# A change to a kernel

A Trainium2 kernel in raw Bass. Each change is traced through the code before it is run; then its result is given, and at the end why.

## The inputs

From the reference program:

~~~python
kernel_name = 'mk_seq_preln_d1_jaxref_r4_848234'
_drawn_inputs = setup_inputs
def setup_inputs(seed: int=0):
    np.random.seed(seed)
    _w = jnp.asarray
    def _L0_attn_setup():
        import jax, jax.numpy as jnp
        import numpy as np
        N_EMBD = 256
        N_HEAD = 16
        HEAD_DIM = N_EMBD // N_HEAD
        LATENT_DIM = N_EMBD // 2
        B, T = (4, 512)
        key = jax.random.key(seed)
        ks = jax.random.split(key, 5)
        def init(k, fan_in, fan_out):
            bound = 1.0 / np.sqrt(fan_in)
            return jax.random.uniform(k, (fan_in, fan_out), jnp.float32, -bound, bound)
        return {'x': jax.random.normal(ks[0], (B, T, N_EMBD), jnp.float32), 'Wc_down': init(ks[1], N_EMBD, LATENT_DIM), 'Wq_up': init(ks[2], LATENT_DIM, N_EMBD), 'Wkv_up': init(ks[3], LATENT_DIM, 2 * HEAD_DIM), 'Wc_proj': init(ks[4], N_EMBD, N_EMBD)}
    _L0_attn_in = _L0_attn_setup()
    def _L0_ffn_setup():
        import jax, jax.numpy as jnp
        import numpy as np
        B, S, N_EMBD = (4, 1024, 256)
        HIDDEN = 4 * N_EMBD
        M_BITS_FC = 3
        M_BITS_PROJ = 3
        BLOCK_K = 32
        def block_quant(v, m_bits, bk):
            *lead, K = v.shape
            vb = v.reshape(*lead, K // bk, bk)
            amax = jnp.max(jnp.abs(vb), axis=-1, keepdims=True)
            tiny = jnp.asarray(2.0 ** (-126), v.dtype)
            e = jnp.floor(jnp.log2(jnp.maximum(amax, tiny)))
            scale = jnp.exp2(e - m_bits)
            q = jnp.round(vb / scale) * scale
            q = vb + jax.lax.stop_gradient(q - vb)
            return q.reshape(v.shape)
        def lowprec_linear(x, w, b, m_bits, bk):
            xq = block_quant(x, m_bits, bk)
            wq = block_quant(w, m_bits, bk)
            return jnp.einsum('bsk,nk->bsn', xq, wq) + b
        key = jax.random.key(seed)
        k0, k1, k2 = jax.random.split(key, 3)
        x = jax.random.normal(k0, (B, S, N_EMBD), jnp.float32)
        w_fc = jax.random.normal(k1, (HIDDEN, N_EMBD), jnp.float32) * (1.0 / np.sqrt(N_EMBD))
        b_fc = jnp.zeros((HIDDEN,), jnp.float32)
        w_proj = jax.random.normal(k2, (N_EMBD, HIDDEN), jnp.float32) * (1.0 / np.sqrt(HIDDEN))
        b_proj = jnp.zeros((N_EMBD,), jnp.float32)
        return {'x': x, 'w_fc': w_fc, 'b_fc': b_fc, 'w_proj': w_proj, 'b_proj': b_proj}
    _L0_ffn_in = _L0_ffn_setup()
    _d = {'L0_attn_x': _L0_attn_in['x'], 'L0_attn_Wc_down': _L0_attn_in['Wc_down'], 'L0_attn_Wq_up': _L0_attn_in['Wq_up'], 'L0_attn_Wkv_up': _L0_attn_in['Wkv_up'], 'L0_attn_Wc_proj': _L0_attn_in['Wc_proj'], 'L0_ffn_w_fc': _L0_ffn_in['w_fc'], 'L0_ffn_b_fc': _L0_ffn_in['b_fc'], 'L0_ffn_w_proj': _L0_ffn_in['w_proj'], 'L0_ffn_b_proj': _L0_ffn_in['b_proj']}
    _x0 = _d['L0_attn_x']
    _d['L0_attn_x'] = jax.random.normal(jax.random.fold_in(jax.random.key(seed), 1), (8, 1024, 256), dtype=_x0.dtype)
    del _x0
    return _d
def setup_inputs(seed=0):
    import zlib
    import numpy as np
    out = dict(_drawn_inputs(seed))
    spreads = {'L0_ffn_b_fc': (0.0, 0.1), 'L0_ffn_b_proj': (0.0, 0.1)}
    factors = {}
    for name, (base, spread) in spreads.items():
        noise = np.random.default_rng([zlib.crc32(name.encode()), seed]).standard_normal(out[name].shape)
        drawn = base * np.exp(spread * noise) if base else spread * noise
        out[name] = jnp.asarray(drawn.astype(out[name].dtype))
    for name, factor in factors.items():
        out[name] = (out[name] * factor).astype(out[name].dtype)
    return out
~~~

## The kernel

This version passes the check below. Parts that the changes do not touch are left out, as marked.

~~~python
from contextlib import ExitStack
import concourse.bass as bass
from concourse import mybir
F32 = mybir.dt.float32
BF16 = mybir.dt.bfloat16
I32 = mybir.dt.int32
ALU = mybir.AluOpType
ACT = mybir.ActivationFunctionType
AX = mybir.AxisListType
P = 128
B, T, C = 8, 1024, 256
H, D = 16, 16
F = 1024
NT = T // P
CHUNK = 512
NCH = T // CHUNK
KC = C // P
KF = F // P
BLK = 32
MBITS = 3
GROUP = 4
NG = H // GROUP
SCALE = 1.0 / float(D) ** 0.5
EPS = 1e-5
SAFE_SCORE = 80.0
SAFE_PRODUCT = 0.95 * SAFE_SCORE / (D * SCALE)
PAIRS = [(0, 0), (0, 1), (1, 0), (0, 2), (1, 1), (2, 0)]
# ... lines 28 to 33 stand in the diff
P_SLOTS = 5
FREE = 1
LAG = 3
def attention_tiles():
    tiles, units = [], []
    for g in range(NG):
        for c in range(NCH):
            for kb in range((c + 1) * CHUNK // P):
                q0 = max(kb * P, c * CHUNK)
# ... lines 43 to 47 left out
                units.append(dict(g=g, c=c, kb=kb, first=kb == 0, last=kb == (c + 1) * CHUNK // P - 1,
                                  tiles=[n for n, t in enumerate(tiles) if t["unit"] == len(units)]))
    return tiles, units
TILES, UNITS = attention_tiles()
NTILE, NUNIT = len(TILES), len(UNITS)
DIAGS = [n for n, t in enumerate(TILES) if t["diag"]]
NYACC = NG * NCH
PV_AT = [u["tiles"][-1] + LAG for u in UNITS]
# ... lines 56 to 73 stand in the diff
def at(table, slot):
    return [k for k, v in table.items() if v == slot]
def wait(eng, sem, value):
    if isinstance(value, int) and value <= 0:
        return
    eng.wait_ge(sem, value)
def hold(eng, sem, tick, value):
    wait(eng, sem, value)
    eng.sem_inc(tick, 1)
def block_kernel(nc, x, wc_down, wq_up, wkv_up, wc_proj, w_fc, b_fc, w_proj, b_proj, out):
    ctx = ExitStack()
    with ctx:
        def sb(name, shape, dt):
            return ctx.enter_context(nc.sbuf_tensor(name, shape, dt))
        def psum(name, shape, dt=F32):
            return ctx.enter_context(nc.psum_tensor(name, shape, dt))
        def sem(name):
            return ctx.enter_context(nc.semaphore(name))
        ident_f = sb("ident_f", [P, P], F32)
# ... lines 93 to 99 stand in the diff
        wq = sb("wq", [P, H * D], F32)
        wkv = sb("wkv", [P, 2 * D], F32)
        wc = sb("wc", [P, KC, C], F32)
        w_fc_t = sb("w_fc_t", [P, KC, F], BF16)
        w_proj_t = sb("w_proj_t", [P, KF, C], BF16)
        xa = sb("xa", [P, NT, C], F32)
        stats = sb("stats", [P, NT, 6], F32)
        mv = sb("mv", [P, NT, 2], F32)
        rstd = sb("rstd", [P, NT], F32)
        xn_t = sb("xn_t", [P, KC, CHUNK], F32)
        lat_t = sb("lat_t", [P, CHUNK], F32)
        qs = sb("qs", [P, KC, 3, T], BF16)
        q_rest = sb("q_rest", [P, KC, CHUNK], F32)
        ks = sb("ks", [D, 3, T], BF16)
# ... lines 114 to 129 stand in the diff
        rstd2 = sb("rstd2", [P, NT], F32)
        xn2 = sb("xn2", [P, NT, C], F32)
        xq = sb("xq", [P, NT, C], BF16)
        xq_t = sb("xq_t", [P, KC, T], BF16)
        x_exp = sb("x_exp", [P, 2, T // BLK], F32)
        h = sb("h", [P, NT, F], F32)
        hq = sb("hq", [P, 2, F], BF16)
# ... lines 137 to 145 left out
        pj = psum("pj", [P, CHUNK])
        fd = psum("fd", [P, CHUNK])
        fd_b = fd[:, :].bitcast(BF16)
        score_b = [score[:, s, :].bitcast(BF16) for s in range(2)]
        w_in = sem("w_in"); ffw_in = sem("ffw_in"); bias_in = sem("bias_in"); bias3_in = sem("bias3_in")
        pool_const = sem("pool_const"); const_ready = sem("const_ready"); ones_ready = sem("ones_ready")
# ... lines 152 to 162 stand in the diff
        ffn1_mm = sem("ffn1_mm"); gelu_done = sem("gelu_done"); hq_done = sem("hq_done"); out_done = sem("out_done")
        rm_mm = sem("rm_mm"); rm_read = sem("rm_read"); rm_max = sem("rm_max"); rm_split = sem("rm_split")
        rm_tr = sem("rm_tr"); rm_rows = sem("rm_rows"); rm_in = sem("rm_in")
# ... lines 166 to 182 stand in the diff
            return exps.unsqueeze(2).broadcast_to([P, exps.shape[1], BLK])
        def p_view(t, slot):
            n = len(t["heads"])
            return probs[:, slot, 0:n * t["step"]].rearrange("p (n w) -> p n w", n=n)[:, :, 0:t["w"]]
# ... lines 187 to 190 left out
        def run(eng, step):
# ... lines 192 to 196 left out
            step(B, False, False, True)
        @block.sync
        def _(sp):
            sp.sem_inc(out_done, FREE)
            sp.dma_start(xa[:, :, :], x_v[0]).then_inc(x_in, 16)
            sp.dma_start(wd[:, :, :], wc_down.rearrange("(k p) n -> p k n", p=P)).then_inc(w_in, 16)
# ... lines 203 to 239 stand in the diff
                    flag = sp.value_load(safe[0:1, 0:1], min_val=0, max_val=1)
                    with sp.If(flag > 0):
                        sp.sem_inc(rm_in, RM_IN)
# ... lines 243 to 280 stand in the diff
            gp = nc.gpsimd
            gp.memset(ident_f[:, :], 0.0).then_inc(pool_const, 1)
            gp.memset(ident_b[:, :], 0.0).then_inc(pool_const, 1)
            gp.memset(future[:, :], 0.0).then_inc(pool_const, 1)
            gp.memset(ones3[:, :], 0.0).then_inc(pool_const, 1)
            gp.memset(neg_half[:, :], -0.5)
# ... lines 287 to 289 left out
            gp.memset(bias3[:, :], 0.0).then_inc(pool_const, 1)
# ... lines 291 to 296 left out
            gp.memset(ones3[0:3, :], 1.0).then_inc(const_ready, 1)
            def mask(b, n):
                t = TILES[n]
                hold(pool, exp_done, pool_tick, b * NTILE + n + 1)
                v = p_view(t, n % P_SLOTS)[:, :, 0:P]
                gp.affine_select(out=v, in_=v, compare_op=ALU.is_ge, fill=0.0, base=0,
                                 pattern=[[0, len(t["heads"])], [1, P]], channel_multiplier=-1).then_inc(mask_done, 1)
            def inverse_deviation(mv_, rstd_, mv_sem, rstd_sem, c):
                hold(pool, mv_sem, pool_tick, c * NT + NT)
# ... lines 306 to 355 stand in the diff
            run(pool, step)
        @block.scalar
        def _(act):
            def exp_tile(b, n, slot):
                t = TILES[n]
                wait(act, s_mm, b * NTILE + n + 1)
                before = n - P_SLOTS
                unit = TILES[before]["unit"] - NUNIT * (before < 0)
                wait(act, pv_done, b * NUNIT + unit + 1)
                nc.scalar.activation(p_view(t, n % P_SLOTS), score_view(t, slot), ACT.Exp, scale=SCALE).then_inc(exp_done, 1)
            def gelu_tile(a, j, slot):
# ... lines 367 to 373 stand in the diff
                        exp_tile(b, n, pos % 2)
                    else:
                        gelu_tile(b - 1, n, pos % 2)
            run(act, step)
        @block.vector
        def _(dve):
            v = nc.vector
            def exponents(exps, src, done, count):
                v.tensor_reduce(exps, src, AX.X, ALU.max, apply_absolute_value=True).then_inc(done, 1)
                wait(dve, done, count + 1)
                bits = exps.bitcast(I32)
                v.tensor_scalar(bits, bits, EXP_MASK, HALF_BIT, op0=ALU.bitwise_and, op1=ALU.bitwise_or).then_inc(done, 1)
                wait(dve, done, count + 2)
                v.scalar_tensor_tensor(src, bcast(exps), ROUND, src, op0=ALU.mult, op1=ALU.add).then_inc(done, 1)
            def quantise(dst, exps, src, done, count):
                exponents(exps, src, done, count)
                wait(dve, done, count + 3)
                v.scalar_tensor_tensor(dst, bcast(exps), -ROUND, src, op0=ALU.mult, op1=ALU.add).then_inc(done, 1)
            def blocks(ap):
                return ap.rearrange("p (n k) -> p n k", k=BLK)
# ... lines 394 to 413 stand in the diff
                        unit = b * NRM + qb * H + hh
                        dve.wait_ge(rm_max, unit + FREE)
                        dve.wait_ge(rm_mm, unit + 1)
                        if qb:
# ... lines 418 to 426 left out
                v.tensor_tensor(nm_rest[:, :, :], neg_max[:, :, :], nm_parts[:, :, 0, :], op=ALU.subtract).then_inc(rm_split, 1)
# ... lines 428 to 430 left out
                v.tensor_tensor(nm_rest[:, :, :], nm_rest[:, :, :], nm_parts[:, :, 1, :], op=ALU.subtract).then_inc(rm_split, 1)
# ... lines 432 to 434 left out
                v.tensor_copy(nm_t[:, :], score_b[1][0:3 * H, 0:T]).then_inc(rm_rows, 1)
            def no_row_maxima(b):
                dve.sem_inc(rm_read, NRM)
# ... lines 438 to 447 stand in the diff
                if kind == "T":
                    v.tensor_copy(xn_t[:, piece[2], :], pj[:, :]).then_inc(pj_read, 1)
                elif kind == "LAT":
# ... lines 451 to 466 stand in the diff
                                  pj[:, 0:4 * D].rearrange("p (j d) -> p j d", d=D)).then_inc(pj_read, 1)
                else:
                    v.tensor_reduce(bound[0:1, 0:2], pj[0:1, 0:2 * P].rearrange("a (n p) -> a n p", n=2), AX.X,
                                    ALU.max).then_inc(pj_read, 1)
                    wait(dve, pj_read, c * N_PROJECT + N_PROJECT)
                    v.tensor_tensor(bound[0:1, 2:3], bound[0:1, 0:1], bound[0:1, 1:2], op=ALU.mult).then_inc(flag_done, 1)
                    wait(dve, flag_done, 3 * c + 1)
                    v.tensor_scalar(bound[0:1, 3:4], bound[0:1, 2:3], SAFE_PRODUCT, None, op0=ALU.is_le).then_inc(flag_done, 1)
                    wait(dve, flag_done, 3 * c + 2)
                    v.tensor_copy(safe[0:1, 0:1], bound[0:1, 3:4]).then_inc(flag_done, 1)
            def feed_piece(a, piece):
                wait(dve, fd_mm, a * N_FEED + FEED.index(piece) + 1)
                kind, n = piece
# ... lines 480 to 497 left out
            def quantise_x(a, u):
                wait(dve, xn2_done, a * NT + 4 * u + 4)
                half = slice(4 * u, 4 * u + 4)
                quantise(blocks(xq[:, half, :].rearrange("p j c -> p (j c)")), x_exp[:, u, :],
                         blocks(xn2[:, half, :].rearrange("p j c -> p (j c)")), xq_done, a * 8 + 4 * u)
            def quantise_h(a, j):
                wait(dve, gelu_done, a * NT + j + 1)
                if j >= 2:
                    wait(dve, fd_mm, a * N_FEED + FEED.index(("HT", j - 2)) + 1)
                quantise(blocks(hq[:, j % 2, :]), h_exp[:, j % 2, :], blocks(h[:, j, :]), hq_done, (a * NT + j) * 4 + FREE)
            def copy_y(b, n):
# ... lines 509 to 520 stand in the diff
                    v.bn_stats(stats[:, j, :], xa[:, j, :]).then_inc(ln1_stats, 1)
                if i == NT // 2 - 1:
                    hold(dve, ln1_stats, dve_tick, c * NT + NT)
# ... lines 524 to 533 stand in the diff
                    wait(dve, s_mm, b * NTILE)
                    v.tensor_copy(k_rows[0:MAXROW, :], k_next[:, :]).then_inc(k_ready, 1)
                    hold(dve, flag_done, dve_tick, 3 * b + 3)
# ... lines 537 to 541 left out
                for s in range(NTILE):
                    if attend and s == LAG:
                        wait(dve, pv_done, b * NUNIT)
                        wait(dve, pj_read, (b + 1) * N_PROJECT)
                        v.tensor_copy(v_ones[:, :, 0:D], v_next[:, :, :]).then_inc(v_ready, 1)
                    if project:
                        for piece in at(PROJECT_AT, s):
# ... lines 549 to 559 stand in the diff
                            quantise_h(b - 1, QUANT_H_AT.index(s))
                    for n, u in enumerate(UNITS):
                        if attend and u["last"] and PV_AT[n] == s:
                            copy_y(b, n)
                        if feed and u["last"] and PV_AT[n] - NTILE == s:
                            copy_y(b - 1, n)
                    for m in range(KC):
                        if attend and RECIP_AT[m] == s:
                            reciprocals(b, m)
                        if feed and RECIP_AT[m] - NTILE == s:
                            reciprocals(b - 1, m)
            run(dve, step)
        @block.tensor
# ... lines 573 to 597 stand in the diff
                    with pe.Fori(0, H) as hh:
                        pe.wait_ge(rm_read, b * NRM + qb * H + hh + FREE)
                        nk = qb * P + P
                        for k0 in range(0, nk, CHUNK):
                            k1 = min(nk, k0 + CHUNK)
                            last = mm(score[:, 0, k0:k1], q_rows[0:MAXROW, hh, qb * P:qb * P + P],
                                      k_rows[0:MAXROW, k0:k1], start=True, stop=True)
                        last.then_inc(rm_mm, 1)
                hold(pe, rm_split, pe_tick, 5 * b + 5)
                for qb in range(NT):
                    last = transpose(score_b[1][0:3 * H, qb * P:qb * P + P],
                                     nm_parts[:, qb, :, :].rearrange("p s h -> p (s h)"), ident_b[:, :])
                last.then_inc(rm_tr, 1)
                wait(pe, rm_rows, b + 1)
# ... lines 612 to 625 stand in the diff
                if kind == "S":
                    wait(pe, exp_done, b * NTILE + n + 1)
                else:
                    wait(pe, gelu_done, b * NT - NT + n + 1)
            def products(b, n):
                u = UNITS[n]
                e = u["g"] * NCH + u["c"]
                wait(pe, exp_done, b * NTILE + u["tiles"][-1] + 1)
                masks = sum(d <= u["tiles"][-1] for d in DIAGS)
                if TILES[u["tiles"][-1]]["diag"]:
# ... lines 636 to 640 left out
                for i in u["tiles"]:
                    t = TILES[i]
                    q = t["q0"] - t["c"] * CHUNK
                    for k, j in enumerate(t["heads"]):
                        last = mm(yacc[32 * j:32 * j + 32, e % 2, q:q + t["w"]], v_ones[:, u["kb"], :],
                                  p_view(t, i % P_SLOTS)[:, k, :], start=u["first"], stop=u["last"])
                last.then_inc(pv_done, 1)
            def project_piece(c, piece):
                idx = c * N_PROJECT + PROJECT.index(piece)
                wait(pe, pj_read, idx)
                kind = piece[0]
                if kind == "T":
                    _, u, k = piece
                    wait(pe, xn_done, c * NT + 4 * u + 4)
                    for i in range(4):
                        last = transpose(pj[:, i * P:i * P + P], xa[:, 4 * u + i, k * P:k * P + P], ident_f[:, :])
                elif kind == "LAT":
                    for k in range(KC):
                        last = mm(pj[:, :], wd[:, k, :], xn_t[:, k, :], start=k == 0, stop=k == KC - 1)
                elif kind == "Q":
                    last = mm(pj[:, :], wq[:, piece[2] * P:piece[2] * P + P], lat_t[:, :], start=True, stop=True)
                elif kind == "K":
                    last = mm(pj[0:D, :], wkv[:, 0:D], lat_t[:, :], start=True, stop=True)
                elif kind == "V":
                    for i in range(4):
                        last = mm(pj[:, i * D:i * D + D], lat_t[:, i * P:i * P + P], wkv[:, D:2 * D], start=True, stop=True)
# ... lines 667 to 671 left out
            def feed_piece(a, piece):
# ... lines 673 to 681 left out
                elif kind == "XT":
                    wait(pe, xq_done, a * 8 + 4 * n + 4)
                    for k in range(KC):
                        for i in range(4):
                            last = transpose(fd_b[:, k * CHUNK + i * P:k * CHUNK + i * P + P],
                                             xq[:, 4 * n + i, k * P:k * P + P], ident_b[:, :])
                elif kind == "HT":
                    wait(pe, hq_done, (a * NT + n) * 4 + 4 + FREE)
                    for k in range(KF):
                        last = transpose(fd_b[:, k * P:k * P + P], hq[:, n % 2, k * P:k * P + P], ident_b[:, :])
                else:
                    mm(fd[:, 0:C], ones3[:, :], bias3[:, F:F + C], start=True, stop=False)
                    for k in range(KF):
                        last = mm(fd[:, 0:C], hq_t[:, n % 2, k, :], w_proj_t[:, k, :], start=False, stop=k == KF - 1)
                last.then_inc(fd_mm, 1)
            def hidden(b, j, slot, user):
# ... lines 698 to 700 left out
                for half in range(2):
                    o = score[:, slot, half * CHUNK:(half + 1) * CHUNK]
                    cols = slice(half * CHUNK, (half + 1) * CHUNK)
                    mm(o, ones3[:, :], bias3[:, cols], start=True, stop=False)
                    for k in range(KC):
                        last = mm(o, xq_t[:, k, j * P:j * P + P], w_fc_t[:, k, cols], start=False, stop=k == KC - 1)
                last.then_inc(ffn1_mm, 1)
            def step(b, project, attend, feed):
# ... lines 709 to 717 left out
                users = [("S", NTILE - 2 - NTILE), ("S", NTILE - 1 - NTILE)] + order
                pos = {x: i for i, x in enumerate(order)}
                for s in range(NTILE):
                    if attend:
                        i = pos["S", s]
                        scores(b, s, i % 2, users[i])
# ... lines 724 to 729 stand in the diff
                        if s == FFN1_AT:
                            for j in range(NT):
                                i = pos["G", j]
                                hidden(b, j, i % 2, users[i])
                    for n in range(NUNIT):
                        if attend and PV_AT[n] == s:
# ... lines 736 to 756 left out
~~~

## The check

Each version is built for the chip and then run in the instruction-level simulator with its race detector on. The run must end, and the outputs must be finite and agree with the reference within bounds. A version can fail by a data race, a semaphore race, a deadlock, NaN or inf, wrong values, a read of memory that it has not written, or a refusal by the build. The simulator fills memory that was never written with NaN and refuses most reads of bytes that still belong to an earlier tile. The race detector takes semaphore waits and drains, with what follows from them, as order. Queue order serves between TensorE's matmuls and transposes, except in the row-tile case below; on another engine it does not order a compute instruction's write after an earlier compute instruction's read, whatever the distance. It also counts as data races, when nothing orders them, two engines on one PSUM bank and 32-partition quadrant, reads included; two matmuls from different row tiles of one tiling mode into one bank and quadrant; and two Pool instructions in which different Q7 cores both read or both write the same 16 partitions, the cores being counted from each operand's start partition. A wait on an engine's compute instruction covers its earlier compute instructions. Most reads of SBUF or PSUM bytes last written under another tensor's name are refused, padding included.

## Change 1, to the kernel above

~~~diff
--- before.py
+++ after.py
@@ -28,6 +28,7 @@
 NP_ = len(PAIRS)
 MAXROW = NP_ * D
 KROWS = MAXROW + 3
+PART3 = 2 * D
 EXP_MASK = 0x7F800000
 HALF_BIT = 0x00400000
 ROUND = float(2 ** (23 - MBITS))
@@ -56,18 +57,22 @@
 Y_AT = [PV_AT[n] for n, u in enumerate(UNITS) if u["last"]]
 PROJECT = [("T", 0, 0), ("T", 0, 1), ("LAT", 0), ("Q", 0, 0), ("Q", 0, 1), ("K", 0), ("V", 0),
            ("T", 1, 0), ("T", 1, 1), ("LAT", 1), ("Q", 1, 0), ("Q", 1, 1), ("K", 1), ("V", 1), ("FLAG",)]
-PROJECT_AT = dict(zip(PROJECT, [14, 15, 17, 19, 20, 23, 24, 31, 33, 36, 39, 42, 45, 48, 58]))
+PROJECT_AT = dict(zip(PROJECT, [12, 13, 15, 18, 20, 22, 24, 31, 33, 36, 39, 42, 45, 48, 53]))
 FEED = [("PROJ", t) for t in range(NT // 2)] + [("XT", u) for u in range(2)]
 FEED += [x for j in range(NT) for x in (("HT", j), ("F2", j))]
-FEED_AT = dict(zip(FEED, [8, 9, 10, 11, 21, 22] + [x for j in range(NT) for x in (30 + 6 * j, 33 + 6 * j)]))
-FFN1_AT = 25
-QUANT_X_AT = [18, 19]
-QUANT_H_AT = [27 + 6 * j for j in range(NT)]
+FEED_AT = dict(zip(FEED, [15, 16, 17, 18, 25, 26] + [x for j in range(NT) for x in (34 + 6 * j, 37 + 6 * j)]))
+FFN1_AT = 28
+QUANT_X_AT = [22, 23]
+QUANT_H_AT = [29 + 6 * j for j in range(NT)]
 LN1_AT = [4, 5, 6, 7]
-NORM1_AT = [8, 9, 10, 11]
-NORM2_AT = [13, 14, 15, 16]
-RECIP_AT = [Y_AT[3] + 3, Y_AT[7] + 3]
-AMAX_AT = 53
+RSTD1_AT, NORM1_AT = 8, [10, 11]
+AMAX_AT = 50
+RSTD2_AT, NORM2_AT = 19, [20, 21]
+RECIP_AT = [Y_AT[3] + 5, Y_AT[7] + 5]
+SCALE_AT = [Y_AT[3] + 11, Y_AT[7] + 11]
+WEIGHT_QUANT_AT = [9, 12]
+WEIGHTS = [(w, i) for w in ("fc", "proj") for i in range(2)]
+WEIGHTS_AT = dict(zip(WEIGHTS, [18, 21, 24, 27]))
 N_PROJECT, N_FEED = len(PROJECT), len(FEED)
 def ring(attend, feed):
     return [x for n in range(NTILE) for x in [("S", n)] * attend + [("G", j) for j in range(NT) if n == FFN1_AT] * feed]
@@ -93,7 +98,7 @@
         ident_b = sb("ident_b", [P, P], BF16)
         future = sb("future", [P, P], F32)
         neg_half = sb("neg_half", [P, NT], F32)
-        zero_rows = sb("zero_rows", [3, T], BF16)
+        zero_rows = sb("zero_rows", [D, T], BF16)
         ones3 = sb("ones3", [P, P], BF16)
         bias3 = sb("bias3", [P, F + C], BF16)
         wd = sb("wd", [P, KC, P], F32)
@@ -114,16 +119,19 @@
         k_rest = sb("k_rest", [D, CHUNK], F32)
         k_next = sb("k_next", [MAXROW, T], BF16)
         v_next = sb("v_next", [P, NT, D], F32)
+        amax_q = sb("amax_q", [P, KC * NCH], F32)
+        amax_k = sb("amax_k", [D, NCH], F32)
         amax = sb("amax", [P, 2], F32)
         bound = sb("bound", [1, 4], F32)
         safe = sb("safe", [1, 1], I32)
-        q_rows = sb("q_rows", [KROWS, H, T], BF16)
+        q_rows = sb("q_rows", [MAXROW + D, H, T], BF16)
         k_rows = sb("k_rows", [KROWS, T], BF16)
         v_ones = sb("v_ones", [P, NT, 2 * D], F32)
         probs = sb("probs", [P, P_SLOTS, 2 * CHUNK], F32)
         y_raw = sb("y_raw", [P, 2, T], F32)
         y_t = sb("y_t", [P, KC, T], F32)
         den = sb("den", [P, KC, T], F32)
+        den_dense = sb("den_dense", [P, KC, 8 * T // P], F32)
         x1 = sb("x1", [P, NT, C], F32)
         stats2 = sb("stats2", [P, NT, 6], F32)
         mv2 = sb("mv2", [P, NT, 2], F32)
@@ -152,11 +160,12 @@
         wquant = sem("wquant"); w_tr = sem("w_tr"); w_ready = sem("w_ready"); bias_split = sem("bias_split")
         x_in = sem("x_in"); ln1_stats = sem("ln1_stats"); ln1_mv = sem("ln1_mv"); ln1_rstd = sem("ln1_rstd")
         xn_done = sem("xn_done"); pj_mm = sem("pj_mm"); pj_read = sem("pj_read"); q_hi = sem("q_hi"); q_lo = sem("q_lo")
-        k_hi = sem("k_hi"); k_lo = sem("k_lo"); k_in = sem("k_in"); q_in = [sem(f"q_in{g}") for g in range(NG)]
-        amax_done = sem("amax_done"); flag_done = sem("flag_done")
+        k_hi = sem("k_hi"); k_lo = sem("k_lo"); k_in = sem("k_in"); q_out = [sem(f"q_out{m}") for m in range(KC)]; q_in = [sem(f"q_in{m}") for m in range(KC)]; zeros_out = sem("zeros_out")
+        amax_parts = sem("amax_parts"); amax_done = sem("amax_done"); flag_done = sem("flag_done")
         k_ready = sem("k_ready"); v_ready = sem("v_ready")
         s_mm = sem("s_mm"); exp_done = sem("exp_done"); mask_done = sem("mask_done"); pv_done = sem("pv_done")
-        y_read = sem("y_read"); y_in = [sem(f"y_in{i}") for i in range(2)]
+        y_read = sem("y_read"); y_out = [sem(f"y_out{i}") for i in range(2)]; y_in = sem("y_in")
+        den_in = sem("den_in"); rden_out = sem("rden_out")
         recip_done = sem("recip_done"); yn_done = sem("yn_done")
         x1_in = sem("x1_in"); fd_mm = sem("fd_mm"); fd_read = sem("fd_read"); ln2_stats = sem("ln2_stats")
         ln2_mv = sem("ln2_mv"); ln2_rstd = sem("ln2_rstd"); xn2_done = sem("xn2_done"); xq_done = sem("xq_done")
@@ -166,17 +175,19 @@
         pool_tick = sem("pool_tick"); dve_tick = sem("dve_tick"); sp_tick = sem("sp_tick"); pe_tick = sem("pe_tick")
         NRM = NT * H
         RM_IN = 3 * H * 16
-        Q_IN = (NP_ * GROUP + 1) * 16
+        Q_IN = NP_ * 16
         K_IN = NP_ * 16
-        Y_IN = 2 * GROUP * 16
         x_v = x.rearrange("b (j p) c -> b p j c", p=P)
         out_v = out.rearrange("b (j p) c -> b p j c", p=P)
+        q_dram = nc.dram_tensor("q_dram", (H, PART3, 3, T), BF16, kind="Internal").ap()
+        y_dram = nc.dram_tensor("y_dram", (H, 2 * D, T), F32, kind="Internal").ap()
+        rden_dram = nc.dram_tensor("rden_dram", (H, T), F32, kind="Internal").ap()
         w_fc_raw = h[:, 0:2, :].rearrange("p a (t k) -> p (a t) k", k=C)
         w_proj_raw = h[:, 2:4, :]
-        w_fc_q = probs[:, 0, :].bitcast(BF16)
-        w_proj_q = probs[:, 1, :].bitcast(BF16)
-        bias_row = y_t[0:1, :, :].rearrange("p k t -> p (k t)")[:, 0:F + C]
-        bias_parts = den[0:1, :, :].rearrange("p k t -> p (k t)").bitcast(BF16)[:, 0:3 * (F + C)].rearrange(
+        w_fc_q = xq[:, :, :].rearrange("p j c -> p (j c)")
+        w_proj_q = hq[:, :, :].rearrange("p a f -> p (a f)")
+        bias_row = xn2[0:1, :, :].rearrange("p k t -> p (k t)")[:, 0:F + C]
+        bias_parts = x1[0:1, :, :].rearrange("p k t -> p (k t)").bitcast(BF16)[:, 0:3 * (F + C)].rearrange(
             "p (s n) -> p s n", s=3)
         w_exp = [x_exp[:, :, :].rearrange("p a n -> p (a n)"), h_exp[:, :, :].rearrange("p a n -> p (a n)")]
         def bcast(exps):
@@ -203,37 +214,51 @@
             sp.dma_start(wq[:, :], wq_up).then_inc(w_in, 16)
             sp.dma_start(wkv[:, :], wkv_up).then_inc(w_in, 16)
             sp.dma_start(wc[:, :, :], wc_proj.rearrange("(k p) n -> p k n", p=P)).then_inc(w_in, 16)
+            sp.dma_start(bias_row[0:1, 0:F], b_fc.rearrange("(a n) -> a n", a=1)).then_inc(bias_in, 16)
+            sp.dma_start(bias_row[0:1, F:F + C], b_proj.rearrange("(a n) -> a n", a=1)).then_inc(bias_in, 16)
             sp.dma_start(w_fc_raw, w_fc.rearrange("(t p) k -> p t k", p=P)).then_inc(ffw_in, 16)
             sp.dma_start(w_proj_raw, w_proj.rearrange("(t p) k -> p t k", p=P)).then_inc(ffw_in, 16)
-            sp.dma_start(bias_row[0:1, 0:F], b_fc.rearrange("(a n) -> a n", a=1)).then_inc(bias_in, 16)
-            sp.dma_start(bias_row[0:1, F:F + C], b_proj.rearrange("(a n) -> a n", a=1)).then_inc(bias_in, 16)
-            sp.wait_ge(bias_split, 5)
             sp.wait_ge(const_ready, 1)
-            for s in range(3):
-                sp.dma_start(bias3[s:s + 1, :], bias_parts[0:1, s, :]).then_inc(bias3_in, 16)
-            def spread_queries(c, g):
-                m = g * GROUP // 8
-                hold(sp, q_lo, sp_tick, c * 8 + 2 * (2 + m) + 2)
-                wait(sp, s_mm, c * NTILE - NTILE + (g + 1) * NTILE // NG)
+            sp.dma_start(q_dram[:, D:PART3, 2, :].rearrange("h d t -> d h t"),
+                         zero_rows[:, :].unsqueeze(1).broadcast_to([D, H, T])).then_inc(zeros_out, 16)
+            def heads(m):
+                return slice(8 * m, 8 * m + 8)
+            def store_queries(c, m):
+                hold(sp, q_lo, sp_tick, c * 4 + 2 + m + 1)
+                wait(sp, q_in[m], c * Q_IN)
+                sp.dma_start(q_dram[heads(m), 0:D, :, :].rearrange("h d a t -> h d (a t)"),
+                             qs[:, m, :, :].rearrange("p a t -> p (a t)")).then_inc(q_out[m], 16)
+            def spread_queries(c, m):
+                hold(sp, q_out[m], sp_tick, c * 16 + 16)
+                wait(sp, s_mm, c * NTILE - NTILE + (m + 1) * NTILE // KC)
                 for i, (a, _) in enumerate(PAIRS):
-                    for hh in range(g * GROUP, (g + 1) * GROUP):
-                        r = hh % 8 * D
-                        sp.dma_start(q_rows[i * D:(i + 1) * D, hh, :], qs[r:r + D, m, a, :]).then_inc(q_in[g], 16)
-                sp.dma_start(q_rows[MAXROW:KROWS, g * GROUP:(g + 1) * GROUP, :],
-                             zero_rows[:, :].unsqueeze(1).broadcast_to([3, GROUP, T])).then_inc(q_in[g], 16)
+                    rows = PART3 if a == 2 else D
+                    sp.dma_start(q_rows[i * D:i * D + rows, heads(m), :],
+                                 q_dram[heads(m), 0:rows, a, :].rearrange("h d t -> d h t")).then_inc(q_in[m], 16)
             def spread_keys(c):
-                wait(sp, k_lo, c * 4 + 4)
+                wait(sp, k_lo, c * 2 + 2)
                 wait(sp, k_ready, c)
                 for i, (_, a) in enumerate(PAIRS):
                     sp.dma_start(k_next[i * D:(i + 1) * D, :], ks[:, a, :]).then_inc(k_in, 16)
-            def gather_y(b, g):
+            def store_y(b, g):
+                if g % 2 == 0:
+                    hold(sp, y_in, sp_tick, (2 * b + g // 2 - 1) * 32)
                 wait(sp, y_read, b * NYACC + 2 * g + 2)
-                if g == 0:
+                sp.dma_start(y_dram[g * GROUP:(g + 1) * GROUP].rearrange("h d t -> (h d) t"),
+                             y_raw[:, g % 2, :]).then_inc(y_out[g % 2], 16)
+            def gather_y(b, m):
+                for i in range(2):
+                    hold(sp, y_out[i], sp_tick, (2 * b + m + 1) * 16)
+                wait(sp, rden_out, (2 * b + m) * 16)
+                sp.dma_start(den_dense[:, m, :], y_dram[heads(m), D, :].rearrange("h (c n) -> h c n", c=P // 8)).then_inc(den_in, 16)
+                if m == 0:
                     wait(sp, fd_mm, b * N_FEED - N_FEED + NT // 2)
-                for j in range(GROUP):
-                    r, m = (g * GROUP + j) % 8 * D, (g * GROUP + j) // 8
-                    for dst, r0 in ((y_t, 32 * j), (den, 32 * j + D)):
-                        sp.dma_start(dst[r:r + D, m, :], y_raw[r0:r0 + D, g % 2, :]).then_inc(y_in[g % 2], 16)
+                sp.dma_start(y_t[:, m, :], y_dram[heads(m), 0:D, :]).then_inc(y_in, 16)
+                wait(sp, recip_done, 2 * b + m + 1)
+                sp.dma_start(rden_dram[heads(m), :].rearrange("h (c n) -> (h c) n", c=P // 8),
+                             den_dense[:, m, :]).then_inc(rden_out, 16)
+                wait(sp, rden_out, (2 * b + m + 1) * 16)
+                sp.dma_start(den[:, m, :], rden_dram[heads(m), :].unsqueeze(1).broadcast_to([8, D, T])).then_inc(y_in, 16)
             def step(b, project, attend, feed):
                 if attend:
                     hold(sp, flag_done, sp_tick, 3 * b + 3)
@@ -243,38 +268,48 @@
                 if project and attend:
                     wait(sp, pj_mm, b * N_PROJECT + PROJECT.index(("T", 1, 1)) + 1)
                     sp.dma_start(xa[:, :, :], x_v[b + 1]).then_inc(x_in, 16)
-                if feed:
-                    gather_y(b - 1, NG - 1)
                 if attend:
-                    spread_queries(b, NG - 1)
+                    spread_queries(b, 1)
                     with sp.If(flag < 1):
                         row_maxima(b)
                 if feed:
                     wait(sp, out_done, 16 * b - 16 + FREE)
                     sp.dma_start(x1[:, :, :], x_v[b - 1]).then_inc(x1_in, 16)
+                    store_y(b - 1, 3)
+                    gather_y(b - 1, 1)
+                if attend and not feed:
+                    sp.wait_ge(bias_split, 5)
+                    for s in range(3):
+                        sp.dma_start(bias3[s:s + 1, :], bias_parts[0:1, s, :]).then_inc(bias3_in, 16)
                 if attend:
+                    store_y(b, 0)
+                    store_y(b, 1)
                     gather_y(b, 0)
-                    gather_y(b, 1)
                 if project:
+                    store_queries(b + 1, 0)
+                    store_queries(b + 1, 1)
                     spread_keys(b + 1)
+                    if not attend:
+                        sp.wait_ge(zeros_out, 16)
                     spread_queries(b + 1, 0)
-                    spread_queries(b + 1, 1)
                 if attend:
-                    gather_y(b, 2)
-                if project:
-                    spread_queries(b + 1, 2)
+                    store_y(b, 2)
                 if feed:
                     wait(sp, fd_read, b * N_FEED + FREE)
                     sp.dma_start(out_v[b - 1], x1[:, :, :]).then_inc(out_done, 16)
             def row_maxima(b):
-                for g in range(NG):
-                    wait(sp, q_in[g], (b + 1) * Q_IN)
+                for m in range(KC):
+                    wait(sp, q_in[m], (b + 1) * Q_IN)
                 wait(sp, rm_rows, b + 1)
                 for s in range(3):
                     for hh in range(H):
                         sp.dma_start(q_rows[MAXROW + s:MAXROW + s + 1, hh, :],
                                      nm_t[s * H + hh:s * H + hh + 1, :]).then_inc(rm_in, 16)
             run(sp, step)
+            sp.wait_ge(rden_out, 32 * B)
+            for i in range(2):
+                sp.wait_ge(q_out[i], 16 * B)
+                sp.wait_ge(y_out[i], 32 * B)
             sp.wait_ge(out_done, 16 * B + FREE)
         @block.gpsimd
         def _(pool):
@@ -306,50 +341,35 @@
                 gp.tensor_scalar(rstd_[:, :], mv_[:, :, 1], EPS, None, op0=ALU.add).then_inc(rstd_sem, 1)
                 hold(pool, rstd_sem, pool_tick, 2 * c + 1)
                 gp.tensor_tensor(rstd_[:, :], rstd_[:, :], neg_half[:, :], op=ALU.pow).then_inc(rstd_sem, 1)
-            def normalise(dst, src, mv_, rstd_, rstd_sem, done, c, tiles):
-                hold(pool, rstd_sem, pool_tick, 2 * c + 2)
-                for j in tiles:
-                    gp.tensor_scalar(dst[:, j, :], src[:, j, :], mv_[:, j, 0:1], rstd_[:, j:j + 1],
-                                     op0=ALU.subtract, op1=ALU.mult).then_inc(done, 1)
-            def low_parts(parts, rest, read, read_at, lo, lo_at):
-                hold(pool, read, pool_tick, read_at)
-                gp.tensor_copy(parts[1], rest).then_inc(lo, 1)
-                hold(pool, lo, pool_tick, lo_at + 1)
+            def third_part(parts, rest, hi, hi_at, lo):
+                hold(pool, hi, pool_tick, hi_at)
                 gp.tensor_tensor(parts[2], rest, parts[1], op=ALU.subtract).then_inc(lo, 1)
             def project_piece(c, piece):
-                done = c * N_PROJECT + PROJECT.index(piece) + 1
                 if piece[0] == "Q":
                     _, u, m = piece
                     cols = slice(u * CHUNK, (u + 1) * CHUNK)
-                    low_parts([qs[:, m, i, cols] for i in range(3)], q_rest[:, m, :], pj_read, done,
-                              q_lo, c * 8 + 2 * (2 * u + m))
+                    third_part([qs[:, m, i, cols] for i in range(3)], q_rest[:, m, :], q_hi, c * 8 + 2 * (2 * u + m) + 2, q_lo)
                 elif piece[0] == "K":
                     u = piece[1]
                     cols = slice(u * CHUNK, (u + 1) * CHUNK)
-                    low_parts([ks[:, i, cols] for i in range(3)], k_rest[:, :], pj_read, done, k_lo, c * 4 + 2 * u)
+                    third_part([ks[:, i, cols] for i in range(3)], k_rest[:, :], k_hi, c * 4 + 2 * u + 2, k_lo)
             def scale_outputs(b, m):
-                hold(pool, recip_done, pool_tick, 2 * b + m + 1)
+                hold(pool, y_in, pool_tick, (2 * b + m + 1) * 32)
                 gp.tensor_tensor(y_t[:, m, :], y_t[:, m, :], den[:, m, :], op=ALU.mult).then_inc(yn_done, 1)
             def step(b, project, attend, feed):
                 for s in range(NTILE):
                     if project:
-                        if s == NORM1_AT[0]:
+                        if s == RSTD1_AT:
                             inverse_deviation(mv, rstd, ln1_mv, ln1_rstd, b + 1)
-                        if s in NORM1_AT:
-                            i = NORM1_AT.index(s)
-                            normalise(xa, xa, mv, rstd, ln1_rstd, xn_done, b + 1, [2 * i, 2 * i + 1])
                         for piece in at(PROJECT_AT, s):
                             project_piece(b + 1, piece)
                     if feed:
-                        if s == NORM2_AT[0]:
+                        if s == RSTD2_AT:
                             inverse_deviation(mv2, rstd2, ln2_mv, ln2_rstd, b - 1)
-                        if s in NORM2_AT:
-                            i = NORM2_AT.index(s)
-                            normalise(xn2, x1, mv2, rstd2, ln2_rstd, xn2_done, b - 1, [2 * i, 2 * i + 1])
                     for m in range(KC):
-                        if attend and RECIP_AT[m] == s:
+                        if attend and SCALE_AT[m] == s:
                             scale_outputs(b, m)
-                        if feed and RECIP_AT[m] - NTILE == s:
+                        if feed and SCALE_AT[m] - NTILE == s:
                             scale_outputs(b - 1, m)
                     if attend and TILES[s]["diag"]:
                         mask(b, s)
@@ -367,7 +387,6 @@
                 wait(act, ffn1_mm, a * NT + j + 1)
                 wait(act, hq_done, a * 4 * NT + FREE)
                 nc.scalar.activation(h[:, j, :], score[:, slot, :], ACT.Gelu).then_inc(gelu_done, 1)
-            act.wait_ge(w_ready, 2)
             def step(b, project, attend, feed):
                 for pos, (kind, n) in enumerate(ring(attend, feed)):
                     if kind == "S":
@@ -394,20 +413,23 @@
             for free in (fd_read, hq_done, rm_read, rm_max):
                 dve.sem_inc(free, FREE)
             v.memset(k_rows[MAXROW:KROWS, :], 1.0).then_inc(ones_ready, 1)
-            dve.wait_ge(ffw_in, 32)
-            quantise(blocks(w_fc_q), w_exp[0], blocks(h[:, 0:2, :].rearrange("p a k -> p (a k)")), wquant, 0)
-            quantise(blocks(w_proj_q), w_exp[1], blocks(h[:, 2:4, :].rearrange("p a k -> p (a k)")), wquant, 4)
-            dve.wait_ge(bias_in, 32)
-            for i in range(3):
-                v.tensor_copy(bias_parts[0:1, i, :], bias_row[0:1, :]).then_inc(bias_split, 1)
-                dve.wait_ge(bias_split, 2 * i + 1)
-                if i < 2:
-                    v.tensor_tensor(bias_row[0:1, :], bias_row[0:1, :], bias_parts[0:1, i, :], op=ALU.subtract).then_inc(bias_split, 1)
-                    dve.wait_ge(bias_split, 2 * i + 2)
-            dve.wait_ge(w_tr, 1)
-            v.tensor_copy(w_fc_t[:, :, :].rearrange("p k n -> p (k n)"), score_b[0]).then_inc(w_ready, 1)
-            dve.wait_ge(w_tr, 2)
-            v.tensor_copy(w_proj_t[:, :, :].rearrange("p k n -> p (k n)"), score_b[1]).then_inc(w_ready, 1)
+            def split_biases():
+                dve.wait_ge(bias_in, 32)
+                for i in range(3):
+                    v.tensor_copy(bias_parts[0:1, i, :], bias_row).then_inc(bias_split, 1)
+                    dve.wait_ge(bias_split, 2 * i + 1)
+                    if i < 2:
+                        v.tensor_tensor(bias_row, bias_row, bias_parts[0:1, i, :], op=ALU.subtract).then_inc(bias_split, 1)
+                        dve.wait_ge(bias_split, 2 * i + 2)
+            def quantise_weights(i):
+                dve.wait_ge(ffw_in, 32)
+                raw = blocks(h[:, 2 * i:2 * i + 2, :].rearrange("p a k -> p (a k)"))
+                quantise(blocks((w_fc_q, w_proj_q)[i]), w_exp[i], raw, wquant, 4 * i)
+            def weight_piece(piece):
+                w, i = piece
+                dve.wait_ge(w_tr, WEIGHTS.index(piece) + 1)
+                dst = (w_fc_t if w == "fc" else w_proj_t)[:, :, :].rearrange("p k n -> p (k n)")
+                v.tensor_copy(dst[:, i * 1024:(i + 1) * 1024], fd_b).then_inc(w_ready, 1)
             def row_maxima(b):
                 for qb in range(NT):
                     with dve.Fori(0, H) as hh:
@@ -438,10 +460,13 @@
                 dve.sem_inc(rm_max, NRM)
                 dve.sem_inc(rm_split, 5)
                 dve.sem_inc(rm_rows, 1)
-            def first_parts(parts, rest, src, hi, hi_at):
-                v.tensor_copy(parts, src).then_inc(hi, 1)
+            def first_parts(parts, rest, src, hi, hi_at, read_at, largest_):
+                v.tensor_copy(parts[0], src).then_inc(hi, 1)
                 wait(dve, hi, hi_at + 1)
-                v.tensor_tensor(rest, src, parts, op=ALU.subtract).then_inc(pj_read, 1)
+                v.tensor_tensor(rest, src, parts[0], op=ALU.subtract).then_inc(pj_read, 1)
+                wait(dve, pj_read, read_at)
+                v.tensor_copy(parts[1], rest).then_inc(hi, 1)
+                v.tensor_reduce(largest_, parts[0], AX.X, ALU.max, apply_absolute_value=True).then_inc(amax_parts, 1)
             def project_piece(c, piece):
                 wait(dve, pj_mm, c * N_PROJECT + PROJECT.index(piece) + 1)
                 kind = piece[0]
@@ -451,16 +476,19 @@
                     v.tensor_copy(lat_t[:, :], pj[:, :]).then_inc(pj_read, 1)
                 elif kind == "Q":
                     _, u, m = piece
-                    for g in (2 * m, 2 * m + 1):
-                        wait(dve, q_in[g], c * Q_IN)
                     n = 2 * u + m
-                    wait(dve, q_lo, c * 8 + 2 * n - 2)
-                    first_parts(qs[:, m, 0, u * CHUNK:(u + 1) * CHUNK], q_rest[:, m, :], pj[:, :], q_hi, c * 4 + n)
+                    wait(dve, q_out[m], c * 16)
+                    wait(dve, q_lo, c * 4 + n - 1)
+                    cols = slice(u * CHUNK, (u + 1) * CHUNK)
+                    first_parts([qs[:, m, i, cols] for i in range(2)], q_rest[:, m, :], pj[:, :], q_hi, c * 8 + 2 * n,
+                                c * N_PROJECT + PROJECT.index(piece) + 1, amax_q[:, n:n + 1])
                 elif kind == "K":
                     u = piece[1]
                     wait(dve, k_in, c * K_IN)
-                    wait(dve, k_lo, c * 4 + 2 * u)
-                    first_parts(ks[:, 0, u * CHUNK:(u + 1) * CHUNK], k_rest[:, :], pj[0:D, :], k_hi, c * 2 + u)
+                    wait(dve, k_lo, c * 2 + u)
+                    cols = slice(u * CHUNK, (u + 1) * CHUNK)
+                    first_parts([ks[:, i, cols] for i in range(2)], k_rest[:, :], pj[0:D, :], k_hi, c * 4 + 2 * u,
+                                c * N_PROJECT + PROJECT.index(piece) + 1, amax_k[:, u:u + 1])
                 elif kind == "V":
                     u = piece[1]
                     v.tensor_copy(v_next[:, 4 * u:4 * u + 4, :],
@@ -509,12 +537,16 @@
                 u = UNITS[n]
                 e = u["g"] * NCH + u["c"]
                 wait(dve, pv_done, b * NUNIT + n + 1)
-                wait(dve, y_in[u["g"] % 2], (2 * b + u["g"] // 2) * Y_IN)
+                wait(dve, y_out[u["g"] % 2], (2 * b + u["g"] // 2) * 16)
                 v.tensor_copy(y_raw[:, u["g"] % 2, u["c"] * CHUNK:(u["c"] + 1) * CHUNK], yacc[:, e % 2, :]).then_inc(y_read, 1)
             def reciprocals(b, m):
-                for i in range(2):
-                    wait(dve, y_in[i], (2 * b + m + 1) * Y_IN)
-                v.reciprocal(den[:, m, :], den[:, m, :]).then_inc(recip_done, 1)
+                wait(dve, den_in, (2 * b + m + 1) * 16)
+                v.reciprocal(den_dense[:, m, :], den_dense[:, m, :]).then_inc(recip_done, 1)
+            def normalise(dst, src, mv_, rstd_, rstd_sem, done, c, half):
+                hold(dve, rstd_sem, dve_tick, 2 * c + 2)
+                for j in range(4 * half, 4 * half + 4):
+                    v.tensor_scalar(dst[:, j, :], src[:, j, :], mv_[:, j, 0:1], rstd_[:, j:j + 1],
+                                    op0=ALU.subtract, op1=ALU.mult).then_inc(done, 1)
             def statistics(c, i):
                 wait(dve, x_in, c * 16 + 16)
                 for j in (2 * i, 2 * i + 1):
@@ -524,10 +556,9 @@
                     for j in range(NT):
                         v.bn_aggr(mv[:, j, :], stats[:, j, :]).then_inc(ln1_mv, 1)
             def largest(c):
-                wait(dve, q_hi, c * 4 + 4)
-                wait(dve, k_hi, c * 2 + 2)
-                v.tensor_reduce(amax[:, 0:1], qs[:, :, 0, :], AX.XY, ALU.max, apply_absolute_value=True).then_inc(amax_done, 1)
-                v.tensor_reduce(amax[0:D, 1:2], ks[:, 0, :], AX.X, ALU.max, apply_absolute_value=True).then_inc(amax_done, 1)
+                wait(dve, amax_parts, (c + 1) * 6)
+                v.tensor_reduce(amax[:, 0:1], amax_q[:, :], AX.X, ALU.max).then_inc(amax_done, 1)
+                v.tensor_reduce(amax[0:D, 1:2], amax_k[:, :], AX.X, ALU.max).then_inc(amax_done, 1)
             def step(b, project, attend, feed):
                 if attend:
                     wait(dve, k_in, (b + 1) * K_IN)
@@ -549,11 +580,22 @@
                             project_piece(b + 1, piece)
                         if s in LN1_AT:
                             statistics(b + 1, LN1_AT.index(s))
+                        if s in NORM1_AT:
+                            normalise(xa, xa, mv, rstd, ln1_rstd, xn_done, b + 1, NORM1_AT.index(s))
                         if s == AMAX_AT:
                             largest(b + 1)
+                    if attend and not feed:
+                        if s == 0:
+                            split_biases()
+                        if s in WEIGHT_QUANT_AT:
+                            quantise_weights(WEIGHT_QUANT_AT.index(s))
+                        for piece in at(WEIGHTS_AT, s):
+                            weight_piece(piece)
                     if feed:
                         for piece in at(FEED_AT, s):
                             feed_piece(b - 1, piece)
+                        if s in NORM2_AT:
+                            normalise(xn2, x1, mv2, rstd2, ln2_rstd, xn2_done, b - 1, NORM2_AT.index(s))
                         if s in QUANT_X_AT:
                             quantise_x(b - 1, QUANT_X_AT.index(s))
                         if s in QUANT_H_AT:
@@ -573,25 +615,25 @@
         def _(pe):
             mm, transpose = nc.tensor.matmul, nc.tensor.transpose
             pe.wait_ge(const_ready, 1)
-            pe.wait_ge(wquant, 4)
-            for k in range(KC):
-                for t in range(KF):
-                    last = transpose(score_b[0][:, k * F + t * P:k * F + t * P + P],
-                                     w_fc_q[:, t * C + k * P:t * C + k * P + P], ident_b[:, :])
-            last.then_inc(w_tr, 1)
-            pe.wait_ge(wquant, 8)
-            for k in range(KF):
-                for t in range(KC):
-                    last = transpose(score_b[1][:, k * C + t * P:k * C + t * P + P],
-                                     w_proj_q[:, t * F + k * P:t * F + k * P + P], ident_b[:, :])
-            last.then_inc(w_tr, 1)
-            pe.wait_ge(w_ready, 2)
             pe.wait_ge(ones_ready, 1)
             pe.wait_ge(w_in, 64)
-            pe.wait_ge(bias3_in, 48)
+            def weight_piece(piece):
+                w, i = piece
+                n = WEIGHTS.index(piece)
+                wait(pe, wquant, 4 if w == "fc" else 8)
+                wait(pe, w_ready, n)
+                if w == "fc":
+                    for t in range(KF):
+                        last = transpose(fd_b[:, t * P:t * P + P], w_fc_q[:, t * C + i * P:t * C + i * P + P], ident_b[:, :])
+                else:
+                    for k in range(4):
+                        for t in range(KC):
+                            at_ = t * F + (4 * i + k) * P
+                            last = transpose(fd_b[:, k * C + t * P:k * C + t * P + P], w_proj_q[:, at_:at_ + P], ident_b[:, :])
+                last.then_inc(w_tr, 1)
             def row_maxima(b):
-                for g in range(NG):
-                    wait(pe, q_in[g], (b + 1) * Q_IN)
+                for m in range(KC):
+                    wait(pe, q_in[m], (b + 1) * Q_IN)
                 wait(pe, k_ready, b + 1)
                 hold(pe, exp_done, pe_tick, b * NTILE)
                 for qb in range(NT):
@@ -612,14 +654,14 @@
             def scores(b, n, slot, user):
                 t = TILES[n]
                 slot_free(b, user)
-                if n % (NTILE // NG) == 0:
-                    wait(pe, q_in[t["g"]], (b + 1) * Q_IN)
+                if n % (NTILE // KC) == 0:
+                    wait(pe, q_in[t["g"] // 2], (b + 1) * Q_IN)
                 if n == 0:
                     wait(pe, k_ready, b + 1)
                     wait(pe, rm_in, (b + 1) * RM_IN)
                 for i, j in enumerate(t["heads"]):
                     last = mm(score[:, slot, i * t["step"]:i * t["step"] + t["w"]], k_rows[:, t["kb"] * P:t["kb"] * P + P],
-                              q_rows[:, t["g"] * GROUP + j, t["q0"]:t["q0"] + t["w"]], start=True, stop=True)
+                              q_rows[0:KROWS, t["g"] * GROUP + j, t["q0"]:t["q0"] + t["w"]], start=True, stop=True)
                 last.then_inc(s_mm, 1)
             def slot_free(b, user):
                 kind, n = user
@@ -724,6 +766,12 @@
                     if project:
                         for piece in at(PROJECT_AT, s):
                             project_piece(b + 1, piece)
+                    if attend and not feed:
+                        for piece in at(WEIGHTS_AT, s):
+                            weight_piece(piece)
+                        if s == NTILE - 1:
+                            pe.wait_ge(bias3_in, 48)
+                            pe.wait_ge(w_ready, len(WEIGHTS))
                     if feed:
                         for piece in at(FEED_AT, s):
                             feed_piece(b - 1, piece)
~~~

### Trace

1. Hunks in order.
- `PART3 = 32`; new slot tables; `WEIGHTS_AT`.
- SBUF: `zero_rows` [16,T], `q_rows` 112 rows, `amax_q`, `amax_k`, `den_dense` [P,2,64].
- Semaphores: `q_out[m]`, `q_in[m]`, `zeros_out`, `amax_parts`, `y_out[i]`, single `y_in`, `den_in`, `rden_out`.
- DRAM `q_dram`, `y_dram`, `rden_dram`; weight and bias staging moves to `xq`, `hq`, `xn2`, `x1`.
- SP: queries, y and denominators bounce through DRAM; new step order.
- Pool: `normalise` leaves; `third_part` replaces `low_parts`; `scale_outputs` waits `y_in`.
- ACT: `w_ready` wait removed.
- DVE: weight and bias preparation in step 0; `first_parts` writes two parts; `normalise` arrives.
- PE: `weight_piece` into `fd_b`; `q_in` per half.

2. Slots. Each group has 4+8=12 units, so NUNIT=48. Tile building is left out. With `step` and 1024 columns per slot, four heads of width ≤256 fit one tile and wider ones need two. That gives 20 tiles per group and NTILE=80, consistent with the old `FEED_AT` ending at 75. On that inference Y_AT = 8, 22, 28, 42, 48, 62, 68, 82; RECIP_AT = 47, 87 (7 next step); SCALE_AT = 53, 93 (13). New `FEED_AT` ends at 37+42=79, inside 80.

3. Space. `q_rows` keeps 32 KiB per partition, and `zero_rows` keeps 2 KiB. Growth is `den_dense` 512 B plus two tiny tiles.

4. Is `zero_rows` fully written? The gpsimd memset of it lies in left-out lines 287 to 296. Its neighbours use `[:, :]`, but its extent and order against `const_ready` are not shown.

5. Query path. `store_queries(c,m)` waits `q_lo ≥ 4c+3+m`; the Pool gives one `q_lo` per Q piece, n=2u+m, so piece (1,m) gives 4c+2+m+1. Pool waited `q_hi ≥ 8c+2n+2`, the `parts[1]` copy, so all three parts are covered. The overwrite of `q_dram` waits `q_in[m] ≥ c*96`, the six spread DMAs of batch c-1. DVE overwrites `qs` after `q_out[m] ≥ 16c`. `q_rest[:, m]` for n=2 waits `q_lo ≥ 4c+1`, the Pool read of n=0. DVE's own read `tensor_copy(parts[1], rest)` of n-2 is covered through Pool's `q_hi` wait.

6. `q_rows` rows. Pair i=5 has a=2: rows 80 to 111, with 96 to 111 from zeros in `q_dram[:, 16:32, 2]`. `zeros_out` is waited before the first spread. Overwrite waits `s_mm ≥ (c-1)*80+40(m+1)`. Row-max rows 96 to 98 are written after `q_in` for both halves. The previous batch's `rm_in` writes are ordered through PE's wait at n=0 and then `s_mm`. Descriptor runs are contiguous in t.

7. Does PE get `q_in[0]` for batch b+1? SP issues it in step b after `gather_y(b,0)`, which needs `recip_done` at DVE slot 47. `store_queries` needs Pool slots 39, 42. `store_y(b,2)` follows (`y_read` 8b+6, slot 62). DVE's `copy_y` of g=2 at slot 48 waits `y_out[0] ≥ (2b+1)*16`, store of g=0, already issued. g=3 at slot 68 waits the store of g=1. No cycle.

8. Start of step b. SP: flag, `xa`, `spread_queries(b,1)` needing `s_mm ≥ 80b`, x1 load, `store_y(b-1,3)` needing `y_read ≥ 8b` (DVE slot 2), `gather_y(b-1,1)`. DVE slot 7 waits `den_in`, available. `copy_y(b, g=0)` at slot 8 waits `y_out[0] ≥ 32b`, the store of (b-1, g=2), done. On the unsafe branch SP's `row_maxima` precedes these and needs only `q_in`, both issued.

9. `y_in` counting. Each gather adds 32: the `y_t` DMA and the `den` DMA. Waits are at multiples of 32. Can increments of gather k+1 fill gather k's count? The Trainium skill, "DMA: Bandwidth & Descriptors", warns that shared semaphores allow this. Before gather(b,1), `store_y(b,2)` holds `y_in ≥ (2b+1-1)*32 = 64b`, covering gathers only up to (b-1,1). The index k=2b+m of gather(b,0) completes at (2b+1)*32, so this hold does not cover it. For g=0 the hold is (2b-1)*32, covering (b-1,0), but not (b-1,1).

10. Is that hold enough for `y_dram`? `store_y(b,0)` overwrites heads 0 to 3, last read by gather(b-1,0): value (2b-1)*32, matched. `store_y(b,2)` overwrites heads 8 to 11, read by gather(b-1,1): value 2b*32, matched. The data hazards close. The `den_dense` read of `y_dram` closes through `recip_done`, which SP waited.

11. The counting question remains: is Pool's wait `y_in ≥ (2b+1)*32` ordered before gather(b,1)'s increments? Between gather(b,0) and gather(b,1)'s `y_t` DMA, SP passes these waits in step b: `q_lo ≥ 4c+4` (Pool slot 42, before slot 53), `k_lo ≥ 2c+2` (Pool slot 45), `y_read`, `fd_read`. In step b+1: `flag_done`, `q_out`, `s_mm ≥ 80(b+1)`. That last covers PE's scores through tile 79 of step b. PE's `products` wait `mask_done` for diagonal tiles, per the `masks` lines; the wait itself is in left-out lines 636 to 640. Diagonal tiles after slot 53 (g=2 chunk 1, g=3) are masked by Pool after `scale_outputs(b,0)`, whose `hold` orders the wait. PE products at slots near 60 to 70 precede score 79. So the level (2b+1)*32 is known reached before gather(b,1) issues. For b=7, `spread_queries` is absent in step 8, but `y_read ≥ 64` follows `pv_done` of the last unit, a diagonal one, giving the same chain.

12. The other direction: gather(b+1,0) against Pool's wait (2b+2)*32 at slot 13. SP first waits `fd_mm` for the PROJ pieces, which need `yn_done` (left-out lines), and `y_out` after slot 22. SP's own hold (2b+1)*32 in `store_y(b+1,0)` comes with gather(b,1) in flight, but step 11 shows that level already reached before those DMAs were issued. Closed on the chain.

13. `den` overwrite. `den[:,0]` in gather(b,0) follows `fd_mm` PROJ of b-1. `den[:,1]` and `y_t[:,1]` follow it by SP order. `rden_dram` heads(m) is rewritten two gathers later; its reader is covered by the `y_in` hold in `store_y`. `den_dense[:,m]` reload waits `rden_out`. The reciprocal write precedes its store via `recip_done`. Shapes: 8×16 partitions × 64 match. `den_in` has one DMA in flight.

14. Weights and biases in step 0. `fd_b` [P,1024] bf16 fits the eight transposes; `w_tr`/`w_ready` alternate. PE waits `w_ready ≥ 4` and `bias3_in` at slot 79. Gelu's write of `h` follows `ffn1_mm`, hence `wquant`. `x1` load in step 1 against the bias3 DMA reads of `x1`: step 1's `spread_queries(1,1)` waits `s_mm ≥ 80`. In PE's slot 79, `scores` comes before `pe.wait_ge(bias3_in, 48)`, so `s_mm = 80` does not cover it. `flag_done` comes from slot 53, `pj_mm` from slot 33, `q_out` from Pool slot 42. `out_done ≥ 16-16+1` is the free tick. Nothing SP waits on follows `bias3_in`.

15. So `sp.dma_start(x1, x_v[0])` overwrites partition 0 of `x1` while the three DMAs reading `bias_parts` have no completion ordered before it. The same skill page says DMAs on one queue are not ordered. Only the unsafe branch (`rm_rows` from PE's step 1) would order it; `SAFE_PRODUCT` = 19 against max|q|·max|k| near 1.6×1.4 sets flag 1, so it is skipped.

16. Other moves: `amax_q` rewrite against `largest` is chained through `amax_done`, FLAG and `pj_mm`. `xn2` normalise follows `bias_split` via Pool/PE chains.

17. Forecast: no deadlock or refusal found; the unordered write of `x1` against the `bias3` reads at step 1 should be reported as a data race.

Verdict before the run: it fails with a data race (chance of passing: 14 in 100).

### Result

The version passed the check.

## Why change 1 passed

A near version failed with a semaphore race:

~~~text
SemaphoreRace: SP (I-78) waits for semaphore $123 q_out >= 16, which can be met by SP (I-66) (incremented it to 16) and also by SP (I-69) (incremented it to 32): on hardware the wait may pass after either.
~~~

From that version to this one (the hunks that bear on the fault; 4 others are left out):

~~~diff
--- before.py
+++ after.py
@@ -161,5 +161,5 @@
         x_in = sem("x_in"); ln1_stats = sem("ln1_stats"); ln1_mv = sem("ln1_mv"); ln1_rstd = sem("ln1_rstd")
         xn_done = sem("xn_done"); pj_mm = sem("pj_mm"); pj_read = sem("pj_read"); q_hi = sem("q_hi"); q_lo = sem("q_lo")
-        k_hi = sem("k_hi"); k_lo = sem("k_lo"); k_in = sem("k_in"); q_out = sem("q_out"); q_in = [sem(f"q_in{m}") for m in range(KC)]; zeros_out = sem("zeros_out")
+        k_hi = sem("k_hi"); k_lo = sem("k_lo"); k_in = sem("k_in"); q_out = [sem(f"q_out{m}") for m in range(KC)]; q_in = [sem(f"q_in{m}") for m in range(KC)]; zeros_out = sem("zeros_out")
         amax_parts = sem("amax_parts"); amax_done = sem("amax_done"); flag_done = sem("flag_done")
         k_ready = sem("k_ready"); v_ready = sem("v_ready")
@@ -228,7 +228,7 @@
                 wait(sp, q_in[m], c * Q_IN)
                 sp.dma_start(q_dram[heads(m), 0:D, :, :].rearrange("h d a t -> h d (a t)"),
-                             qs[:, m, :, :].rearrange("p a t -> p (a t)")).then_inc(q_out, 16)
+                             qs[:, m, :, :].rearrange("p a t -> p (a t)")).then_inc(q_out[m], 16)
             def spread_queries(c, m):
-                wait(sp, q_out, c * 32 + 16 * m + 16)
+                hold(sp, q_out[m], sp_tick, c * 16 + 16)
                 wait(sp, s_mm, c * NTILE - NTILE + (m + 1) * NTILE // KC)
                 for i, (a, _) in enumerate(PAIRS):
@@ -477,5 +478,5 @@
                     _, u, m = piece
                     n = 2 * u + m
-                    wait(dve, q_out, c * 32)
+                    wait(dve, q_out[m], c * 16)
                     wait(dve, q_lo, c * 4 + n - 1)
                     cols = slice(u * CHUNK, (u + 1) * CHUNK)
~~~

The weakest place is the query bounce through `q_dram`. SP issues `store_queries(b + 1, 0)` and `store_queries(b + 1, 1)` back to back, so both stores can be in flight.

In the near version both raised one `q_out`, and `wait(sp, q_out, c * 32 + 16 * m + 16)` is 16 for c=0, m=0. That is the message's wait at I-78. I-66 and I-69 are likely the two stores. The rule comes from the message, and the Trainium skill, "DMA: Bandwidth & Descriptors", agrees: increments of a second DMA in flight can fill the count.

Here `.then_inc(q_out[m], 16)` and `hold(sp, q_out[m], sp_tick, c * 16 + 16)` leave one store able to meet each wait. The next store on `q_out[m]` follows `wait(sp, q_in[m], c * Q_IN)`, which covers spreads issued after that hold. DVE's `wait(dve, q_out[m], c * 16)` precedes the `q_lo` that store c needs.

The `x1` load has no printed wait on `bias3_in`. It is likely ordered by `hold(sp, y_out[i], ...)` in `gather_y(0, 0)`, a full wait on 128-partition stores that SP issued after the `bias3` DMAs. How the detector derives that order is not printed, and the chip was not run.

The trace in hindsight. Steps 14 and 15 went wrong. "Nothing SP waits on follows `bias3_in`" searched only for chains through that semaphore. It skipped SP's waits on its own later DMAs in step 0: `store_y(b, 0)` and `store_y(b, 1)` are issued after the `bias3` DMAs, and `gather_y(b, 0)` holds for their full count before step 1 loads `x1`.

"DMAs on one queue are not ordered" overstated the skill page. Its warning concerns reading what an earlier DMA writes. It also states that an earlier descriptor has finished reading once a later one on that ring completes, and these `store_y` stores, with 128 rows on both sides, use all 16 engines. The passing version has these lines and no race was reported.

Step 5 recounted data order but never asked whether one store alone meets each `q_out[m]` wait.

Step 8's "needs only `q_in`" is false: `row_maxima` also waits on `rm_rows`.

To carry over. Before calling a DMA's overwrite of an earlier DMA's source a race, list the full-count waits on later DMAs of the same issuing queue that lie between them, and how many engines those DMAs use. When stores are issued back to back, check that every increment a wait does not count is ordered after that wait or after the increments it counts.
